# A change to a kernel

A Trainium2 kernel in raw Bass. Each change is traced through the code before it is run; then its result is given, and at the end why.

## The inputs

From the reference program:

~~~python
kernel_name = 'mk_decoder_preln_d1_seqx_r8_1fa57f'
~~~

The reference program's inputs, by name, type and shape:

~~~text
x: float32 [8, 128, 512]
ctx_4096: float32 [8, 128, 512]
mask_BxSxS2_bk0: bool [8, 128, 128]
L0_attn_freqs_cos: float32 [1, 64]
L0_attn_freqs_sin: float32 [1, 64]
L0_attn_wq: float32 [4096, 512]
L0_attn_wk: float32 [1024, 512]
L0_attn_wv: float32 [1024, 512]
L0_attn_wo: float32 [512, 4096]
L0_attn_k_cache: float32 [128, 32, 8, 128]
L0_attn_v_cache: float32 [128, 32, 8, 128]
L0_attn_block_idx: int32 [16]
L0_xattn_position_bias: float32 [32, 128, 128]
L0_xattn_ln_weight: float32 [512]
L0_xattn_w_q: float32 [4096, 512]
L0_xattn_w_k: float32 [4096, 512]
L0_xattn_w_v: float32 [4096, 512]
L0_xattn_w_out: float32 [512, 4096]
L0_ffn_W1: float32 [512, 2048]
L0_ffn_b1: float32 [2048]
L0_ffn_W2: float32 [2048, 512]
L0_ffn_b2: float32 [512]
~~~

## The kernel

This version passes the check below. Parts that the changes do not touch are left out, as marked.

~~~python
from contextlib import ExitStack
import concourse.bass as bass
from concourse import mybir
F32 = mybir.dt.float32
F32R = mybir.dt.float32r
U8 = mybir.dt.uint8
I32 = mybir.dt.int32
ALU = mybir.AluOpType
ACT = mybir.ActivationFunctionType
AX_X = mybir.AxisListType.X
P = 128
B, D = 8, 512
C = D // P
TOK = B * P
HALF = TOK // 2
# ... lines 16 to 22 left out
FF = 4 * D
NF = FF // P
UNITS = 2 * NH
NG = NF // 2
HALF_S = [0, 1, 2, 3, 4, 6, 8, 10]
LATE_S = [5, 7, 9, 11, 12, 13, 14, 15]
# ... lines 29 to 32 left out
def decoder_layer(nc, x, ctxT, mask, fcos, fsin, wq, wk, wv, wo, kc, vc, bidx,
                  xbias, lnw, xwq, xwk, xwv, xwo, w1, b1, w2, b2, out):
    with ExitStack() as ctx:
# ... lines 36 to 39 left out
        def sem(name):
            return ctx.enter_context(nc.semaphore(name))
        xacc = sb(ctx, "xacc", [P, B, D])
        xT_hi, xT_lo = pair(ctx, "xT", [P, C, TOK])
        ident = sb(ctx, "ident", [P, P])
        stats = sb(ctx, "stats", [P, B, 6])
# ... lines 46 to 80 left out
        with ExitStack() as ph:
# ... lines 82 to 92 left out
            xwo_hi, xwo_lo = pair(ph, "xwo", [P, 2, D])
            anykey = sb(ph, "anykey", [P, B])
# ... lines 95 to 98 left out
            with ExitStack() as pro:
                xn2 = sb(pro, "xn2", [P, B, D])
# ... lines 101 to 106 left out
        def at(name, offset, shape, dt=F32):
            return nc.alloc_sbuf_tensor_at(name, shape, dt, offset=offset)
        def pair_at(name, offset, shape):
            size = 4
            for n in shape[1:]:
                size *= n
            return at(name + "_hi", offset, shape, F32R), at(name + "_lo", offset + size, shape, F32R)
        xB_hi, xB_lo = pair_at("xB", 32896, [P, 4, 2, HALF])
        xS_hi, xS_lo = pair_at("xS", 66848, [P, 3, 2, HALF])
        we_raw = at("we_raw", 91424, [P, 2, C, P])
        we_hi, we_lo = pair_at("we", 95520, [P, 3, C, P])
        w2_hi, w2_lo = pair_at("w2", 107808, [P, 2, D])
# ... lines 119 to 125 stand in the diff
        hid = at("hid", 193824, [P, 2, HALF])
        hid_hi, hid_lo = pair_at("hidden", 197920, [P, 2, HALF])
# ... lines 128 to 134 stand in the diff
        hid1_lo = at("hid1_lo", 167200, [P, 2, NF, P], F32R)
        finite = at("finite", 187680, [P, 2, D], I32)
        ysum = at("ysum", 191776, [P, 2, D])
        bank = ctx.enter_context(nc.psum_tensor("bank", [P, 8, 512], F32))
        s_x = [sem(f"x_then_w2again_in{b}") for b in range(B)]
        s_rope_in, s_idx_in = sem("rope_in"), sem("idx_in")
        s_kcache, s_vcache = sem("kcache_in"), sem("vcache_in")
        s_kvraw = [sem(f"kvraw_in{i}") for i in range(2)]
        s_ident = sem("ident_made")
        s_dve, s_pool = sem("dve_chain"), sem("pool_chain")
        L = {}
        for p in (1, 2, 3):
            for e in ("stat", "sqrt", "xn", "tr", "hi", "lo"):
                L[p, e] = sem(f"ln{p}_{e}")
        s_rope = sem("rope_made")
        s_kvhi, s_kvlo, s_kvmm, s_knew, s_ktr, s_kvev = (sem(n) for n in (
            "kv_hi_made", "kv_lo_made", "kv_product", "knew_roped", "knew_transposed", "kv_evacuated"))
        s_wqraw = [sem(f"wqraw_in{i}") for i in range(2)]
        s_woraw = [sem(f"woraw_in{i}") for i in range(2)]
        s_xl, s_factor = sem("centred_weighted"), sem("factors_made")
        a_rot1, c_r1, c_s1 = sem("a_rot_products"), sem("c_reciprocal"), sem("c_score_hi")
        a = {n: sem("a_" + n) for n in (
            "Khi", "Klo", "Vhi", "Vlo", "rot", "wqhi", "wqlo", "wohi", "wolo", "S", "max", "exp", "tr",
            "pThi", "pTlo", "pv", "oThi", "oTlo", "q", "qhi", "qlo", "rinv", "wo", "y")}
        s_ctx, s_mask, s_lnw = [sem(f"ctx_in{i}") for i in range(2)], sem("mask_in"), sem("lnw_in")
        s_xb = sem("residual_and_bias")
        s_chi, s_clo, s_neg, s_any = sem("ctx_hi_made"), sem("ctx_lo_made"), sem("negmask_made"), sem("anykey_made")
        s_xraw = {n: [sem(f"x{n}raw_in{i}") for i in range(2)] for n in ("q", "k", "o", "bias")}
        s_xvraw = sem("xvraw_in")
        LAST1 = 4 * UNITS
        c = {n: sem("c_" + n) for n in (
            "qwhi", "qwlo", "kwhi", "kwlo", "vwhi", "vwlo", "owhi", "owlo", "comb", "S", "score", "max", "exp",
            "tr", "pThi", "pTlo", "pv", "ohi", "osum", "oThi", "oTlo", "q", "qhi", "qlo", "k", "khi", "klo", "v", "vhi", "vlo",
            "rinv", "wo", "y", "res")}
        s_weraw = [sem(f"weraw_in{i}") for i in range(2)]
        s_wlraw = sem("wlraw_in")
        s_w2raw = [sem(f"w2raw_in{i}") for i in range(2)]
        s_b, s_b1 = sem("b2_in"), sem("b1_in")
        f_after = {"P1": "q", "P2": "qhi", "P3": "qlo", "P4": "rinv", "P5": "oThi", "P6": "oTlo", "P7": "pv",
                   "p1": "wqhi", "u2": "wqlo", "u4": "wohi", "c12": "wolo", "c22": "rot",
                   "c11": "wo", "u3": "y", "c21": "Khi", "g12": "Klo", "g22": "Vhi", "hid": "Vlo",
                   "S0": "S", "S": "max", "T": "exp", "xf": "tr", "Thi": "pThi", "Tlo": "pTlo"}
        a_total = {"q": UNITS, "qhi": UNITS, "qlo": UNITS, "rinv": UNITS, "oThi": UNITS, "oTlo": UNITS, "pv": UNITS,
                   "wqhi": NH, "wqlo": NH, "wohi": NH, "wolo": NH, "rot": NH,
                   "Khi": NH // 2, "Klo": NH // 2, "Vhi": NH // 2, "Vlo": NH // 2, "S": LAST1, "wo": LAST1, "y": LAST1, "max": LAST1, "exp": LAST1,
                   "tr": KT * UNITS, "pThi": KT * UNITS, "pTlo": KT * UNITS}
        f = {n: sem("f_" + n) for n in (
            "wehi", "welo", "wlhi", "wllo", "w2hi", "w2lo",
            "hhi", "hlo", "y0", "ahi", "alo", "alo2", "g1hi", "g1lo", "y1", "sum", "finite", "fin")}
        f0 = {n: 0 for n in f}
        for n, was in f_after.items():
            f[n], f0[n] = a[was], a_total[was]
        s_out = sem("out_written")
# ... lines 188 to 195 left out
        E_bank = [bank[:, i, :] for i in range(2)]
# ... lines 197 to 201 left out
        def p4_bank(g):
            return L_bank if g < NG - 1 else E_bank[0]
# ... lines 204 to 209 left out
        def _(sp):
# ... lines 211 to 213 left out
            for b in range(4):
                sp.dma_start(xacc[:, b, :], x[b]).then_inc(s_x[b], 16)
            for h in range(2):
                sp.dma_start(wq_raw[:, h], wq[h]).then_inc(s_wqraw[h], 16)
            for b in range(4, B):
                sp.dma_start(xacc[:, b, :], x[b]).then_inc(s_x[b], 16)
# ... lines 220 to 258 left out
            for ch in range(C):
# ... lines 260 to 262 left out
                elif ch >= 2:
                    sp.wait_ge(s_clo, ch - 1)
                sp.dma_start(c_raw[:, ch % 2, :], ctxT[:, ch, :]).then_inc(s_ctx[ch % 2], 16)
            sp.wait_ge(a["S"], LAST1)
# ... lines 267 to 270 left out
            for h in range(2):
                sp.dma_start(bias_sb[:, h], xbias[h]).then_inc(s_xraw["bias"][h], 16)
            sp.dma_start(xwk_raw[:, 1], xwk[1]).then_inc(s_xraw["k"][1], 16)
            sp.dma_start(xwq_raw[:, 1], xwq[1]).then_inc(s_xraw["q"][1], 16)
            sp.wait_ge(a["wo"], LAST1)
# ... lines 276 to 280 left out
            def c_load(it, u):
# ... lines 282 to 285 left out
                if not static or h + 2 < NH:
# ... lines 287 to 293 left out
                    sp.dma_start(bias_sb[:, hp], xbias[bass.ds(h + 2, 1)].rearrange("a p n -> (a p) n"))\
                      .then_inc(s_xraw["bias"][hp], 16)
# ... lines 296 to 308 left out
            def early(g):
                if g >= 2:
                    sp.wait_ge(f["wehi"], f0["wehi"] + g - 1)
                    sp.wait_ge(f["welo"], f0["welo"] + g - 1)
                sp.dma_start(we_raw[:, g % 2], w1[2 * g]).then_inc(s_weraw[g % 2], 16)
            def second(s_):
                if s_ >= 2:
                    sp.wait_ge(f["w2hi"], f0["w2hi"] + s_ - 1)
# ... lines 317 to 335 stand in the diff
            second(1)
            for n in range(NF):
                sp.dma_start(b1_sb[:, n:n + 1], b1[n]).then_inc(s_b1, 16)
# ... lines 339 to 344 stand in the diff
            second(3)
# ... lines 346 to 362 stand in the diff
                sp.dma_start(out[b], xacc[:, b, :]).then_inc(s_out, 16)
            sp.wait_ge(s_out, 16 * B)
        @block.gpsimd
        def _(pool):
            g = nc.gpsimd
            chain = [0]
            def link(ins):
                chain[0] += 1
                ins.then_inc(s_pool, 1)
                pool.wait_ge(s_pool, chain[0])
            link(g.memset(ident[:, :], 0.0))
# ... lines 374 to 389 left out
            def split_wq(h, hp, loads, first=False):
                rotate(None if first else h, hp, loads).then_inc(a_rot1, 1)
                pool.wait_ge(a_rot1, h + 1)
                g.tensor_tensor(wq_rot[:, :, :], wq_cos[:, :, :], wq_sin[:, :, :], ALU.add).then_inc(a["rot"], 1)
                pool.wait_ge(a["wqhi"], h + 1)
                pool.wait_ge(a["rot"], h + 1)
                g.tensor_tensor(wq_lo[:, hp], wq_rot[:, :, :], wq_hi[:, hp], ALU.subtract).then_inc(a["wqlo"], 1)
            def split_lo(dst, raw, hi, hi_sem, h, lo_sem):
                pool.wait_ge(hi_sem, h + 1)
                g.tensor_tensor(dst, raw, hi, ALU.subtract).then_inc(lo_sem, 1)
# ... lines 400 to 403 left out
            def a_step(it, u):
# ... lines 405 to 409 left out
                if isinstance(h, int) and UNITS - 6 <= it * 8 + u < UNITS - 2:
                    ch = it * 8 + u - (UNITS - 6)
# ... lines 412 to 423 left out
            g.tensor_scalar(negmask[:, :, :], mask_sb[:, :, :], -NEG, NEG, ALU.mult, ALU.add).then_inc(s_neg, 1)
            def bias_mask(n, half, hp, loads):
                pool.wait_ge(s_xraw["bias"][hp], loads)
                g.tensor_tensor(comb[:, half], bias_sb[:, hp].unsqueeze(1).to_broadcast([P, 4, P]),
                                negmask[:, 4 * half:4 * half + 4, :], ALU.add).then_inc(c["comb"], 1)
            pool.wait_ge(s_neg, 1)
            pool.wait_ge(a["wo"], LAST1)
# ... lines 431 to 453 left out
            def early_lo(g):
                pool.wait_ge(f["wehi"], f0["wehi"] + g + 1)
                g_ = g % 3
                nc.gpsimd.tensor_tensor(we_lo[:, g_], we_raw[:, g % 2], we_hi[:, g_], ALU.subtract)\
                  .then_inc(f["welo"], 1)
            def second_lo(s_):
                pool.wait_ge(f["w2hi"], f0["w2hi"] + s_ + 1)
# ... lines 461 to 479 stand in the diff
            early_lo(2)
# ... lines 481 to 507 stand in the diff
            s = nc.scalar
            def copy(dst, src):
                return s.activation(dst, src, ACT.Copy)
            def ln_sqrt(p, cnt):
                tiles = slice(4 * ((cnt - 1) // (2 if p == 2 else 1)), 4 * ((cnt - 1) // (2 if p == 2 else 1)) + 4)
                act.wait_ge(L[p, "stat"], cnt)
                s.activation(nrm[:, 1, tiles], nrm[:, 0, tiles], ACT.Sqrt).then_inc(L[p, "sqrt"], 1)
            def ln_hi(p, half):
                for b in range(4 * half, 4 * half + 4):
                    act.wait_ge(L[p, "tr"], b + 1)
                    copy(xT_hi[:, :, b * P:(b + 1) * P],
                         bank[:, ln_bank(p, b), :].rearrange("p (c n) -> p c n", c=C)).then_inc(L[p, "hi"], 1)
            def ln_scale(half):
                for b in range(4 * half, 4 * half + 4):
                    act.wait_ge(s_xl, b + 1)
                    act.wait_ge(s_factor, half + 1)
                    s.activation(xn2[:, b, :], xn2[:, b, :], ACT.Copy, scale=nrm[:, 6, b:b + 1])\
                     .then_inc(L[2, "xn"], 1)
            def kv_split(m):
# ... lines 527 to 529 left out
                copy(kv_stage[m % 2][0][:, :, :], kv_raw[:, m % 2]).then_inc(s_kvhi, 1)
# ... lines 531 to 540 left out
            def wq_split(h, hp):
                act.wait_ge(a["rot"], h + 1)
                copy(wq_hi[:, hp], wq_rot[:, :, :]).then_inc(a["wqhi"], 1)
            def raw_split(hi, raw, in_sem, loads, out_sem):
                act.wait_ge(in_sem, loads)
                copy(hi, raw).then_inc(out_sem, 1)
            def kv_group(grp, slot):
                act.wait_ge(s_kcache, 16 * TOPK)
                act.wait_ge(s_vcache, 16 * TOPK)
                copy(K_hi[:, slot].rearrange("p (b t) -> p b t", t=BLOCK), K_all[:, :, grp, :]).then_inc(a["Khi"], 1)
                copy(V_hi[:, slot], V_all[:, :, bass.ds(grp * P, P)] if not isinstance(grp, int)
                     else V_all[:, :, grp * P:(grp + 1) * P]).then_inc(a["Vhi"], 1)
            def exps(n, slot, i):
                act.wait_ge(a["max"], 4 * n + i + 1)
                s.activation(prob[:, slot, i, :].rearrange("p (a t) -> p a t", a=2), S_bank[i % 2], ACT.Exp,
                             bias=negmax[:, slot, i:i + 1], scale=1.0,
                             accum_out=rowsum[:, slot, i:i + 1]).then_inc(a["exp"], 1)
            def q_evac(n, k, cnt):
                act.wait_ge(a["q"], cnt)
                copy(q_hi[:, k], M_bank).then_inc(a["qhi"], 1)
# ... lines 561 to 580 left out
            def a_step(it, u):
# ... lines 582 to 611 left out
                if static and UNITS - 6 <= n < UNITS - 2:
                    ch = n - (UNITS - 6)
# ... lines 614 to 629 left out
            def c_exps(n, slot):
                for i in range(4):
                    act.wait_ge(c["max"], n + 1)
                    s.activation(xprob[:, slot, i, :], xscore[:, slot, i, :], ACT.Exp,
                                 bias=negmax[:, slot, i:i + 1], scale=1.0,
# ... lines 635 to 644 left out
            def early_hi(g):
                if g >= 3:
                    act.wait_ge(f["P2"], f0["P2"] + g - 2)
                raw_split(we_hi[:, g % 3], we_raw[:, g % 2], s_weraw[g % 2], 16 * (g // 2 + 1), f["wehi"])
            def second_hi(s_):
                if s_ >= 2:
                    act.wait_ge(f["y0"], f0["y0"] + s_ - 1)
                raw_split(w2_hi[:, s_ % 2], w2_raw[:, s_ % 2], s_w2raw[s_ % 2], 16 * (s_ // 2 + 1), f["w2hi"])
# ... lines 653 to 671 left out
            def c_step(it, u):
# ... lines 673 to 677 left out
                copy(xpT[:, :, 0, :], XT_bank.rearrange("p (t n) -> p t n", t=4)).then_inc(c["pThi"], 1)
# ... lines 679 to 687 left out
                if more2:
                    act.wait_ge(c["q"], n + 3)
                    copy(xq_hi[:, k], XQ_bank).then_inc(c["qhi"], 1)
# ... lines 691 to 693 left out
                copy(xo[:, 0], XO_bank[:, :, 0:P]).then_inc(c["ohi"], 1)
                act.wait_ge(c["osum"], n + 1)
                copy(xoT_hi[:, k].rearrange("p (t n) -> p t n", t=4), xo[:, 1]).then_inc(c["oThi"], 1)
# ... lines 697 to 707 left out
                if static and n == UNITS - 2:
                    early_hi(0)
                    early_hi(1)
                    second_hi(0)
                if static and n == UNITS - 1:
                    early_hi(2)
                    second_hi(1)
            c_step(0, 0)
            with act.Fori(0, 14) as it:
                for u in range(1, 5):
                    c_step(it, u)
            for u in range(1, 8):
                c_step(14, u)
            def late_hi(g):
# ... lines 722 to 728 stand in the diff
                src = bank[:, ln_bank(3, b), :]
                copy(xB_hi[:, 0:2, :, cols], src.rearrange("p (k c n) -> p k c n", k=2, c=2)).then_inc(L[3, "hi"], 1)
                copy(xf[:, 0, :, cols], src.rearrange("p (c n) -> p c n", c=C)).then_inc(f["xf"], 1)
            def x_second(b):
                act.wait_ge(L[3, "tr"], b + 1)
                cols = slice((b - 4) * P, (b - 3) * P)
                src = bank[:, ln_bank(3, b), :].rearrange("p (c n) -> p c n", c=C)
                copy(xB_hi[:, 2, :, cols], src[:, 2:4, :]).then_inc(L[3, "hi"], 1)
                copy(xf[:, 1, :, cols], src).then_inc(f["xf"], 1)
            def t_hi(n, dst, src):
                act.wait_ge(f["T"], f0["T"] + n)
                copy(dst, src).then_inc(f["Thi"], 1)
            def p1_copy(g):
                act.wait_ge(f["P1"], f0["P1"] + g + 1)
                if g >= 5:
                    act.wait_ge(f["u4"], f0["u4"] + g - 4)
                    act.wait_ge(f["u3"], f0["u3"] + g - 4)
                copy(part[:, g % 5], E_bank[0]).then_inc(f["p1"], 1)
            def hidden_first(s_, unit, src):
                s.activation(hid[:, s_ % 2], src, ACT.Gelu_apprx_tanh, bias=b1_sb[:, unit:unit + 1],
                             scale=1.0).then_inc(f["hid"], 1)
                act.wait_ge(f["hid"], f0["hid"] + s_ + 1)
                if s_ >= 2:
                    act.wait_ge(f["y0"], f0["y0"] + s_ - 1)
                copy(hid_hi[:, s_ % 2], hid[:, s_ % 2]).then_inc(f["hhi"], 1)
            def hidden_early(g):
                act.wait_ge(f["c11"], f0["c11"] + g + 1)
# ... lines 756 to 764 stand in the diff
                             scale=1.0).then_inc(f[gone], 1)
            ln_sqrt(3, 1)
            for b in range(4):
# ... lines 768 to 813 stand in the diff
                copy(hid1_hi[:, t_ % 2, 4 * q:4 * q + 4], hid1[:, 4 * q:4 * q + 4, t_ * P:(t_ + 1) * P])\
                    .then_inc(f["g1hi"], 1)
            act.wait_ge(f["wllo"], f0["wllo"] + NG)
            act.wait_ge(f["g22"], f0["g22"] + NG)
            for q in range(4):
                for n in range(4 * q, 4 * q + 4):
# ... lines 820 to 826 left out
        def _(dve):
            v = nc.vector
            chain = [0]
            def link(ins):
                chain[0] += 1
                ins.then_inc(s_dve, 1)
                dve.wait_ge(s_dve, chain[0])
            def newton(p, cnt, sl, dst):
                dve.wait_ge(L[p, "sqrt"], cnt)
                link(v.reciprocal(nrm[:, 2, sl], nrm[:, 1, sl]))
                link(v.tensor_tensor(nrm[:, 3, sl], nrm[:, 2, sl], nrm[:, 2, sl], ALU.mult))
                link(v.tensor_tensor(nrm[:, 4, sl], nrm[:, 3, sl], nrm[:, 0, sl], ALU.mult))
                link(v.tensor_scalar(nrm[:, 3, sl], nrm[:, 4, sl], -0.5, 1.5, ALU.mult, ALU.add))
                link(v.tensor_tensor(nrm[:, dst, sl], nrm[:, 2, sl], nrm[:, 3, sl], ALU.mult))
            def ln_stats(half):
                for b in range(4 * half, 4 * half + 4):
                    last = v.bn_stats(stats[:, b, :], xacc[:, b, :])
                link(last)
            def layernorm(p, xn, half, meanwhile=None):
                sl = slice(4 * half, 4 * half + 4)
                cnt = (2 if p == 2 else 1) * half
                for b in range(4 * half, 4 * half + 4):
                    last = v.bn_aggr(meanvar[:, b, :], stats[:, b, :])
                link(last)
                v.tensor_scalar(nrm[:, 0, sl], meanvar[:, sl, 1], EPS, None, ALU.add).then_inc(L[p, "stat"], 1)
                if p == 2:
                    for b in range(4 * half, 4 * half + 4):
                        v.scalar_tensor_tensor(xn[:, b, :], xacc[:, b, :], meanvar[:, b, 0:1], lnw_sb[:, :],
                                               ALU.subtract, ALU.mult).then_inc(s_xl, 1)
                if meanwhile:
                    meanwhile()
                newton(p, cnt + 1, sl, 5)
                if p == 2:
                    link(v.tensor_tensor(nrm[:, 6, sl], nrm[:, 5, sl], nrm[:, 5, sl], ALU.mult))
                    link(v.tensor_tensor(nrm[:, 6, sl], nrm[:, 6, sl], meanvar[:, sl, 1], ALU.mult))
                    v.tensor_scalar(nrm[:, 0, sl], nrm[:, 6, sl], EPS, None, ALU.add).then_inc(L[p, "stat"], 1)
                    newton(p, cnt + 2, sl, 7)
                    v.tensor_scalar(nrm[:, 8, sl], nrm[:, 5, sl], 1.0, None, ALU.add)
                    v.scalar_tensor_tensor(nrm[:, 9, sl], meanvar[:, sl, 0], -1.0, nrm[:, 5, sl],
                                           ALU.mult, ALU.mult)
                    v.tensor_tensor(nrm[:, 6, sl], nrm[:, 5, sl], nrm[:, 7, sl], ALU.mult).then_inc(s_factor, 1)
                else:
                    for b in range(4 * half, 4 * half + 4):
                        v.tensor_scalar(xn[:, b, :], xacc[:, b, :], meanvar[:, b, 0:1],
                                        nrm[:, 5, b:b + 1], ALU.subtract, ALU.mult).then_inc(L[p, "xn"], 1)
# ... lines 872 to 1015 left out
            def c_step(it, u):
# ... lines 1017 to 1024 left out
                v.tensor_tensor(xpT[:, :, 1, :], XT_bank.rearrange("p (t n) -> p t n", t=4), xpT[:, :, 0, :],
                                ALU.subtract).then_inc(c["pTlo"], 1)
# ... lines 1027 to 1040 left out
                if more2:
                    dve.wait_ge(c["qhi"], n + 3)
                    v.tensor_tensor(xq_lo[:, k], XQ_bank, xq_hi[:, k], ALU.subtract).then_inc(c["qlo"], 1)
# ... lines 1044 to 1050 left out
                v.tensor_tensor(xo[:, 1], XO_bank[:, :, P:2 * P], xo[:, 0], ALU.add)\
# ... lines 1052 to 1055 left out
                v.tensor_tensor(xoT_lo[:, k].rearrange("p (t n) -> p t n", t=4), xo[:, 1],
                                xoT_hi[:, k].rearrange("p (t n) -> p t n", t=4),
                                ALU.subtract).then_inc(c["oTlo"], 1)
# ... lines 1059 to 1064 left out
            dve.wait_ge(c["res"], B)
# ... lines 1066 to 1068 left out
            for u in range(1, 8):
                c_step(14, u)
            dve.wait_ge(c["rinv"], UNITS)
            dve.wait_ge(c["y"], LAST1 - 4)
            ln_stats(0)
            def last_outputs():
                for i in range(4):
# ... lines 1076 to 1091 stand in the diff
                 .then_inc(f["hlo"], 1)
            def x_second_lo(b):
                dve.wait_ge(L[3, "hi"], b + 1)
                dve.wait_ge(f["xf"], f0["xf"] + b + 1)
                cols = slice((b - 4) * P, (b - 3) * P)
                v.tensor_tensor(xB_lo[:, 2, :, cols], xf[:, 1, 2:4, cols],
                                xB_hi[:, 2, :, cols], ALU.subtract).then_inc(L[3, "lo"], 1)
            def t_lo(n, dst, src, hi):
                dve.wait_ge(f["Thi"], f0["Thi"] + n)
                v.tensor_tensor(dst, src, hi, ALU.subtract).then_inc(f["Tlo"], 1)
            def c11(g):
                dve.wait_ge(f["P2"], f0["P2"] + g + 1)
# ... lines 1104 to 1131 stand in the diff
                v.tensor_tensor(part[:, g % 5], p6_bank(g), part[:, g % 5], ALU.add).then_inc(f["u2"], 1)
# ... lines 1133 to 1140 stand in the diff
                dve.wait_ge(f["u2"], f0["u2"] + g + 1)
                if g:
                    dve.wait_ge(f["g12"], f0["g12"] + g)
                v.tensor_tensor(late[:, 1], Z_bank, part[:, g % 5], ALU.add).then_inc(f["u4"], 1)
            def c22(g):
                dve.wait_ge(f["u3"], f0["u3"] + g + 1)
                if g:
                    dve.wait_ge(f["g22"], f0["g22"] + g)
                v.tensor_tensor(late[:, 2], Z_bank, late[:, 0], ALU.add).then_inc(f["c22"], 1)
            def c12(g):
                dve.wait_ge(f["P3"], f0["P3"] + g + 1)
                dve.wait_ge(f["u4"], f0["u4"] + g + 1)
# ... lines 1153 to 1160 stand in the diff
                u3(g)
                c22(g)
                if g + 4 < NG:
                    c11(g + 4)
                    h_lo(HALF_S[g + 4])
                c12(g)
                c21(g)
# ... lines 1168 to 1181 stand in the diff
                cols = slice(t_ * P, (t_ + 1) * P)
                v.tensor_tensor(hid1_lo[:, t_ % 2, 4 * q:4 * q + 4], hid1[:, 4 * q:4 * q + 4, cols],
                                hid1_hi[:, t_ % 2, 4 * q:4 * q + 4], ALU.subtract).then_inc(f["g1lo"], 1)
            def finish(b, y):
                if b >= 2:
                    dve.wait_ge(f["fin"], f0["fin"] + b - 1)
                v.tensor_scalar(finite[:, b % 2], y, 0.0, 0.0, ALU.mult, ALU.is_equal).then_inc(f["finite"], 1)
                if b == 0:
                    dve.wait_ge(s_xb, B)
                v.tensor_tensor(ysum[:, b % 2], y, xacc[:, b, :], ALU.add).then_inc(f["sum"], 1)
                dve.wait_ge(f["finite"], f0["finite"] + b + 1)
                dve.wait_ge(f["sum"], f0["sum"] + b + 1)
                v.copy_predicated(xacc[:, b, :], finite[:, b % 2], ysum[:, b % 2]).then_inc(f["fin"], 1)
# ... lines 1195 to 1201 left out
            dve.wait_ge(f["y0"], f0["y0"] + NF)
# ... lines 1203 to 1216 left out
        def _(pe):
# ... lines 1218 to 1228 left out
            def ln_transpose(p, xn, half):
                for b in range(4 * half, 4 * half + 4):
                    pe.wait_ge(L[p, "xn"], b + 1)
                    if p < 3 and b >= 4:
                        pe.wait_ge(L[p, "lo"], b - 3)
# ... lines 1234 to 1265 left out
            def scores(n, k, ks, i):
                cols = slice(i * P, (i + 1) * P)
# ... lines 1268 to 1365 left out
            def c_scores(n, k):
                pe.wait_ge(c["qlo"], n + 1)
                pe.wait_ge(c["klo"], n + 1)
                for i in range(4):
                    cols = slice(i * P, (i + 1) * P)
# ... lines 1371 to 1491 left out
            def p1(g):
                pe.wait_ge(f["welo"], f0["welo"] + g + 1)
                if g:
                    pe.wait_ge(f["p1"], f0["p1"] + g)
                product(E_bank[0], early_w(g, 0), xb(0)).then_inc(f["P1"], 1)
            def p2(g):
                if g:
                    pe.wait_ge(f["c11"], f0["c11"] + g)
                product(E_bank[1], early_w(g, 1), xb(1)).then_inc(f["P2"], 1)
            def p6(g):
                pe.wait_ge(f["wllo"], f0["wllo"] + g + 1)
                if g == 0:
                    pe.wait_ge(f["Tlo"], f0["Tlo"] + 4)
                elif g < 4:
                    pe.wait_ge(f["c21"], f0["c21"] + g)
                elif g == 4:
                    pe.wait_ge(f["p1"], f0["p1"] + NG)
                elif g == 5:
                    pe.wait_ge(f["c11"], f0["c11"] + NG)
# ... lines 1511 to 1513 left out
            def p5(g):
                if g:
                    pe.wait_ge(f["c12"], f0["c12"] + g)
                product(Z_bank, late_w(g, 1), xb(3)).then_inc(f["P5"], 1)
            def p7(g):
                if g < 4:
                    pe.wait_ge(f["u2"], f0["u2"] + g + 1)
                else:
                    pe.wait_ge(f["c21"], f0["c21"] + g)
                product(L_bank, late_w(g, 3), xs(1)).then_inc(f["P7"], 1)
            def p3(g):
                if g < NG - 1:
                    pe.wait_ge(f["c22"], f0["c22"] + g + 1)
                else:
                    pe.wait_ge(f["u3"], f0["u3"] + NG)
                product(p3_bank(g), late_w(g, 4), xb(2)).then_inc(f["P3"], 1)
            def p4(g):
                if g < NG - 1:
                    pe.wait_ge(f["u3"], f0["u3"] + g + 1)
                else:
                    pe.wait_ge(f["u2"], f0["u2"] + g)
                product(p4_bank(g), late_w(g, 0), xs(2)).then_inc(f["P4"], 1)
            def y0(s_, tiles):
                if 0 in tiles:
                    pe.wait_ge(f["hlo"], f0["hlo"] + s_ + 1)
                    pe.wait_ge(f["w2lo"], f0["w2lo"] + s_ + 1)
                for i in tiles:
                    last = mm3(Y_bank[i], [z[:, s_ % 2, i * P:(i + 1) * P] for z in (hid_hi, hid_lo)],
                               [z[:, s_ % 2, :] for z in (w2_hi, w2_lo)], s_ == 0, s_ == NF - 1)
# ... lines 1543 to 1564 stand in the diff
            for g in range(4):
                fill = 3 if g == 0 else LATE_S[g - 1]
                p6(g)
                y0(fill, FIRST)
                p5(g)
                p1(g + 4)
                p7(g)
                p2(g + 4)
                p3(g)
                y0(fill, LAST)
                p4(g)
                y0(HALF_S[g + 4], EVERY)
# ... lines 1577 to 1592 stand in the diff
            pe.wait_ge(f["u2"], f0["u2"] + NG)
            pe.wait_ge(f["c12"], f0["c12"] + NG)
            pe.wait_ge(f["c21"], f0["c21"] + NG)
            for t_ in range(4):
                for n in range(NF):
                    if n % 4 == 0:
                        pe.wait_ge(f["g1lo"], f0["g1lo"] + 4 * t_ + n // 4 + 1)
                    if t_ == 0:
                        if n % 3 == 2:
                            pe.wait_ge(f["alo2"], f0["alo2"] + n // 3 + 1)
                        else:
                            pe.wait_ge(f["alo"], f0["alo"] + n - n // 3 + 1)
                    last = mm3(Y1_bank[t_], [z[:, t_ % 2, n, :] for z in (hid1_hi, hid1_lo)],
                               [z[:, n, :] for z in (w2all_hi, w2all_lo)], n == 0, n == NF - 1)
                last.then_inc(f["y1"], 1)
def layouts(i):
# ... lines 1609 to 1612 left out
    def four_heads(w):
        return w.reshape(2, D, C, P).transpose(0, 3, 2, 1)
# ... lines 1615 to 1654 left out
~~~

## The check

Each version is built for the chip and then run in the instruction-level simulator with its race detector on. The run must end, and the outputs must be finite and agree with the reference within bounds. A version can fail by a data race, a semaphore race, a deadlock, NaN or inf, wrong values, a read of memory that it has not written, or a refusal by the build. The simulator fills memory that was never written with NaN and refuses most reads of bytes that still belong to an earlier tile.

## Change 1, to the kernel above

~~~diff
--- before.py
+++ after.py
@@ -119,7 +119,7 @@
         xn3 = at("xn3", 116000, [P, B, D])
         xf = at("xf", 132384, [P, 2, C, HALF])
         hid1 = at("hid1", 116000, [P, NF, HALF])
-        wl_f = at("wl_f", 148768, [P, 8, 2, P])
+        wl_f = [at("wl_f0", 148768, [P, 8, 2, P]), at("wl_f1", 214304, [P, 8, 2, P])]
         wl_hi, wl_lo = pair_at("wl", 156960, [P, 2, 5, 2, P])
         part = at("part", 177440, [P, 5, HALF])
         late = at("late", 187680, [P, 3, HALF])
@@ -128,7 +128,7 @@
         w2_raw = at("w2_raw", 224608, [P, 2, D])
         b1_sb = at("b1_sb", 228704, [P, NF])
         b2_sb = at("b2_sb", 222560, [P, D])
-        w2_again = at("w2_again", 206112, [P, 8, D])
+        w2_again = at("w2_again", 206112, [P, 4, D])
         w2all_hi = at("w2all_hi", 32896, [P, NF, D], F32R)
         w2all_lo = at("w2all_lo", 66848, [P, NF, D], F32R)
         hid1_hi = at("hid1_hi", 148768, [P, 2, NF, P], F32R)
@@ -317,19 +317,19 @@
                     sp.wait_ge(f["w2lo"], f0["w2lo"] + s_ - 1)
                 sp.dma_start(w2_raw[:, s_ % 2], w2[Y_ORDER[s_]]).then_inc(s_w2raw[s_ % 2], 16)
             def late_weights(g):
-                if g:
-                    sp.wait_ge(f["wlhi"], f0["wlhi"] + g)
-                    sp.wait_ge(f["wllo"], f0["wllo"] + g)
-                sp.dma_start(wl_f[:, 0:4].rearrange("p (a s) c n -> p a (s c) n", a=2),
+                if g >= 2:
+                    sp.wait_ge(f["wlhi"], f0["wlhi"] + g - 1)
+                    sp.wait_ge(f["wllo"], f0["wllo"] + g - 1)
+                sp.dma_start(wl_f[g % 2][:, 0:4].rearrange("p (a s) c n -> p a (s c) n", a=2),
                              w1[2 * g:2 * g + 2].rearrange("a p c n -> p a c n")).then_inc(s_wlraw, 16)
             def again(n):
-                if n >= 8:
-                    sp.wait_ge(f["ahi"], f0["ahi"] + n - 7)
-                    if (n - 8) % 3 == 2:
-                        sp.wait_ge(f["alo2"], f0["alo2"] + (n - 8) // 3 + 1)
+                if n >= 4:
+                    sp.wait_ge(f["ahi"], f0["ahi"] + n - 3)
+                    if (n - 4) % 3 == 2:
+                        sp.wait_ge(f["alo2"], f0["alo2"] + (n - 4) // 3 + 1)
                     else:
-                        sp.wait_ge(f["alo"], f0["alo"] + n - 8 - (n - 8) // 3 + 1)
-                sp.dma_start(w2_again[:, n % 8], w2[n]).then_inc(s_x[n % 8], 16)
+                        sp.wait_ge(f["alo"], f0["alo"] + n - 4 - (n - 4) // 3 + 1)
+                sp.dma_start(w2_again[:, n % 4], w2[n]).then_inc(s_x[n % 4], 16)
             early(0)
             early(1)
             second(0)
@@ -339,6 +339,7 @@
             early(2)
             sp.wait_ge(c["wo"], LAST1)
             late_weights(0)
+            late_weights(1)
             sp.dma_start(b2_sb[:, :], b2.partition_broadcast(P)).then_inc(s_b, 16)
             early(3)
             second(2)
@@ -346,17 +347,17 @@
             early(4)
             second(4)
             for g in range(NG):
-                if g + 1 < NG:
-                    late_weights(g + 1)
+                if g + 2 < NG:
+                    late_weights(g + 2)
                 if g + 5 < NG:
                     early(g + 5)
-                if g < 2:
-                    for n in range(4 * g, 4 * g + 4):
+                if g == 0:
+                    for n in range(4):
                         again(n)
                 for s_ in (5 + 2 * g, 6 + 2 * g) if g < 3 else (8 + g,):
                     if s_ < NF:
                         second(s_)
-            for n in range(8, NF):
+            for n in range(4, NF):
                 again(n)
             for b in range(B):
                 sp.wait_ge(f["fin"], f0["fin"] + b + 1)
@@ -461,19 +462,20 @@
                 g.tensor_tensor(w2_lo[:, s_ % 2], w2_raw[:, s_ % 2], w2_hi[:, s_ % 2], ALU.subtract)\
                  .then_inc(f["w2lo"], 1)
             def late_sums(n):
+                w = wl_f[n % 2]
                 pool.wait_ge(s_wlraw, 16 * (n + 1))
-                if n:
-                    pool.wait_ge(f["wlhi"], f0["wlhi"] + n)
-                    pool.wait_ge(f["wllo"], f0["wllo"] + n)
-                g.tensor_tensor(wl_f[:, 4], wl_f[:, 2], wl_f[:, 3], ALU.add).then_inc(f["S0"], 1)
-                g.tensor_tensor(wl_f[:, 6], wl_f[:, 0], wl_f[:, 2], ALU.subtract)
+                if n >= 2:
+                    pool.wait_ge(f["wlhi"], f0["wlhi"] + n - 1)
+                    pool.wait_ge(f["wllo"], f0["wllo"] + n - 1)
+                g.tensor_tensor(w[:, 4], w[:, 2], w[:, 3], ALU.add).then_inc(f["S0"], 1)
+                g.tensor_tensor(w[:, 6], w[:, 0], w[:, 2], ALU.subtract)
                 pool.wait_ge(f["S0"], f0["S0"] + 2 * n + 1)
-                g.tensor_tensor(wl_f[:, 5], wl_f[:, 4], wl_f[:, 0], ALU.subtract).then_inc(f["S0"], 1)
+                g.tensor_tensor(w[:, 5], w[:, 4], w[:, 0], ALU.subtract).then_inc(f["S0"], 1)
                 pool.wait_ge(f["S0"], f0["S0"] + 2 * n + 2)
-                g.tensor_tensor(wl_f[:, 7], wl_f[:, 1], wl_f[:, 5], ALU.subtract).then_inc(f["S"], 1)
+                g.tensor_tensor(w[:, 7], w[:, 1], w[:, 5], ALU.subtract).then_inc(f["S"], 1)
             def late_lo(n):
                 pool.wait_ge(f["wlhi"], f0["wlhi"] + n + 1)
-                g.tensor_tensor(wl_lo[:, n % 2], wl_f[:, 3:8], wl_hi[:, n % 2], ALU.subtract).then_inc(f["wllo"], 1)
+                g.tensor_tensor(wl_lo[:, n % 2], wl_f[n % 2][:, 3:8], wl_hi[:, n % 2], ALU.subtract).then_inc(f["wllo"], 1)
             early_lo(0)
             early_lo(1)
             second_lo(0)
@@ -481,27 +483,32 @@
             second_lo(1)
             pool.wait_ge(c["wo"], LAST1)
             late_sums(0)
-            late_lo(0)
+            late_sums(1)
+            pool.wait_ge(s_b, 16)
+            def bias(b):
+                g.tensor_tensor(xacc[:, b, :], xacc[:, b, :], b2_sb[:, :], ALU.add).then_inc(s_xb, 1)
             early_lo(3)
             second_lo(2)
+            early_lo(4)
+            late_lo(0)
             second_lo(3)
-            early_lo(4)
-            pool.wait_ge(s_b, 16)
+            pool.wait_ge(L[3, "xn"], B)
             for n in range(NG):
-                if n + 1 < NG:
-                    late_sums(n + 1)
-                    late_lo(n + 1)
                 if n + 4 < NG:
                     second_lo(HALF_S[n + 4])
                 if n + 5 < NG:
                     early_lo(n + 5)
+                if n + 1 < NG:
+                    late_lo(n + 1)
+                if n + 2 < NG:
+                    late_sums(n + 2)
                 second_lo(LATE_S[n])
-                if n == 0:
-                    pool.wait_ge(L[3, "xn"], B)
-                g.tensor_tensor(xacc[:, n, :], xacc[:, n, :], b2_sb[:, :], ALU.add).then_inc(s_xb, 1)
+                if n < 4:
+                    bias(2 * n)
+                    bias(2 * n + 1)
             for n in range(2, NF, 3):
                 pool.wait_ge(f["ahi"], f0["ahi"] + n + 1)
-                g.tensor_tensor(w2all_lo[:, n], w2_again[:, n % 8], w2all_hi[:, n], ALU.subtract)\
+                g.tensor_tensor(w2all_lo[:, n], w2_again[:, n % 4], w2all_hi[:, n], ALU.subtract)\
                  .then_inc(f["alo2"], 1)
         @block.scalar
         def _(act):
@@ -722,7 +729,7 @@
                 act.wait_ge(f["S"], f0["S"] + g + 1)
                 if g >= 2:
                     act.wait_ge(f["P4"], f0["P4"] + g - 1)
-                copy(wl_hi[:, g % 2], wl_f[:, 3:8]).then_inc(f["wlhi"], 1)
+                copy(wl_hi[:, g % 2], wl_f[g % 2][:, 3:8]).then_inc(f["wlhi"], 1)
             def x_first(b):
                 act.wait_ge(L[3, "tr"], b + 1)
                 cols = slice(b * P, (b + 1) * P)
@@ -756,9 +763,7 @@
                 hidden_first(HALF_S[g], 2 * g, hid[:, HALF_S[g] % 2])
             def hidden_late(g):
                 act.wait_ge(f["c21"], f0["c21"] + g + 1)
-                if LATE_S[g] >= 2:
-                    act.wait_ge(f["hlo"], f0["hlo"] + LATE_S[g] - 1)
-                hidden_first(LATE_S[g], 2 * g + 1, late[:, 0])
+                hidden_first(LATE_S[g], 2 * g + 1, hid[:, LATE_S[g] % 2])
             def hidden_second(g, made, gone, unit, src):
                 act.wait_ge(f[made], f0[made] + g + 1)
                 s.activation(hid1[:, unit], src, ACT.Gelu_apprx_tanh, bias=b1_sb[:, unit:unit + 1],
@@ -768,46 +773,50 @@
                 x_first(b)
             ln_sqrt(3, 2)
             p1_copy(0)
+            early_hi(3)
             p1_copy(1)
             act.wait_ge(s_b1, 16 * NF)
-            hidden_early(0)
-            early_hi(3)
             x_second(4)
             x_second(5)
+            hidden_early(0)
             hidden_early(1)
-            p1_copy(2)
+            early_hi(4)
             x_second(6)
             x_second(7)
+            p1_copy(2)
+            second_hi(2)
+            t_hi(1, xB_hi[:, 3], xf[:, 0, 0:2])
+            hidden_early(2)
             late_hi(0)
-            t_hi(1, xB_hi[:, 3], xf[:, 0, 0:2])
-            second_hi(2)
+            p1_copy(3)
             t_hi(2, xS_hi[:, 0], xf[:, 1, 2:4])
             t_hi(3, xS_hi[:, 1], xf[:, 1, 0:2])
-            p1_copy(3)
+            second_hi(3)
             t_hi(4, xS_hi[:, 2], xf[:, 0, 2:4])
-            hidden_early(2)
-            early_hi(4)
-            second_hi(3)
             hidden_early(3)
             for g in range(NG):
-                if g + 1 < NG:
-                    late_hi(g + 1)
                 if g + 4 < NG:
                     second_hi(HALF_S[g + 4])
                     p1_copy(g + 4)
+                if g + 1 < NG:
+                    late_hi(g + 1)
+                if g + 1 == NG:
+                    second_hi(LATE_S[g])
+                    hidden_late(g)
                 hidden_second(g, "c22", "g22", 2 * g + 1, late[:, 2])
                 if g + 4 < NG:
                     hidden_early(g + 4)
                 if g + 5 < NG:
                     early_hi(g + 5)
                 hidden_second(g, "c12", "g12", 2 * g, late[:, 1])
-                second_hi(LATE_S[g])
-                hidden_late(g)
+                if g + 1 < NG:
+                    second_hi(LATE_S[g])
+                    hidden_late(g)
             def again_hi(n):
-                act.wait_ge(s_x[n % 8], 16 * (n // 8 + 2))
+                act.wait_ge(s_x[n % 4], 16 * (n // 4 + 2))
                 if n == 0:
                     act.wait_ge(f["P4"], f0["P4"] + NG)
-                copy(w2all_hi[:, n], w2_again[:, n % 8]).then_inc(f["ahi"], 1)
+                copy(w2all_hi[:, n], w2_again[:, n % 4]).then_inc(f["ahi"], 1)
             def hid1_split(t_, q):
                 if t_ >= 2:
                     act.wait_ge(f["y1"], f0["y1"] + t_ - 1)
@@ -1076,16 +1085,18 @@
                     accumulate(c, UNITS - 1, 1, 1, i, bank[:, 4 + i, :], None)
             layernorm(3, xn3, 0, meanwhile=last_outputs)
             dve.wait_ge(c["y"], LAST1)
-            ln_stats(1)
-            def x_first_lo():
-                for b in range(4):
-                    dve.wait_ge(L[3, "hi"], b + 1)
-                    dve.wait_ge(f["xf"], f0["xf"] + b + 1)
-                    cols = slice(b * P, (b + 1) * P)
-                    v.tensor_tensor(xB_lo[:, 0:2, :, cols],
-                                    xf[:, 0, :, cols].rearrange("p (k c) n -> p k c n", k=2),
-                                    xB_hi[:, 0:2, :, cols], ALU.subtract).then_inc(L[3, "lo"], 1)
-            layernorm(3, xn3, 1, meanwhile=x_first_lo)
+            def x_first_lo(b):
+                dve.wait_ge(L[3, "hi"], b + 1)
+                dve.wait_ge(f["xf"], f0["xf"] + b + 1)
+                cols = slice(b * P, (b + 1) * P)
+                v.tensor_tensor(xB_lo[:, 0:2, :, cols],
+                                xf[:, 0, :, cols].rearrange("p (k c) n -> p k c n", k=2),
+                                xB_hi[:, 0:2, :, cols], ALU.subtract).then_inc(L[3, "lo"], 1)
+            for b in range(4):
+                last = v.bn_stats(stats[:, 4 + b, :], xacc[:, 4 + b, :])
+                x_first_lo(b)
+            link(last)
+            layernorm(3, xn3, 1)
             def h_lo(s_):
                 dve.wait_ge(f["hhi"], f0["hhi"] + s_ + 1)
                 v.tensor_tensor(hid_lo[:, s_ % 2], hid[:, s_ % 2], hid_hi[:, s_ % 2], ALU.subtract)\
@@ -1104,28 +1115,28 @@
                 dve.wait_ge(f["p1"], f0["p1"] + g + 1)
                 v.tensor_tensor(hid[:, HALF_S[g] % 2], E_bank[1], part[:, g % 5], ALU.add).then_inc(f["c11"], 1)
             c11(0)
+            c11(1)
             x_second_lo(4)
             x_second_lo(5)
             h_lo(0)
-            c11(1)
             x_second_lo(6)
             x_second_lo(7)
+            h_lo(1)
             dve.wait_ge(f["xf"], f0["xf"] + B)
             v.tensor_tensor(xf[:, 0, 0:2], xf[:, 1, 0:2], xf[:, 0, 0:2], ALU.subtract).then_inc(f["T"], 1)
+            c11(2)
             dve.wait_ge(f["T"], f0["T"] + 1)
             link(v.tensor_tensor(xf[:, 1, 0:2], xf[:, 1, 2:4], xf[:, 1, 0:2], ALU.subtract))
             v.tensor_tensor(xf[:, 1, 2:4], xf[:, 1, 2:4], xf[:, 0, 0:2], ALU.subtract).then_inc(f["T"], 2)
+            h_lo(2)
             dve.wait_ge(f["T"], f0["T"] + 3)
             v.tensor_tensor(xf[:, 0, 2:4], xf[:, 0, 2:4], xf[:, 1, 2:4], ALU.subtract).then_inc(f["T"], 1)
+            t_lo(2, xS_lo[:, 0], xf[:, 1, 2:4], xS_hi[:, 0])
+            c11(3)
             t_lo(1, xB_lo[:, 3], xf[:, 0, 0:2], xB_hi[:, 3])
-            h_lo(1)
-            c11(2)
-            t_lo(2, xS_lo[:, 0], xf[:, 1, 2:4], xS_hi[:, 0])
             t_lo(3, xS_lo[:, 1], xf[:, 1, 0:2], xS_hi[:, 1])
+            h_lo(3)
             t_lo(4, xS_lo[:, 2], xf[:, 0, 2:4], xS_hi[:, 2])
-            h_lo(2)
-            c11(3)
-            h_lo(3)
             def u2(g):
                 dve.wait_ge(f["P6"], f0["P6"] + g + 1)
                 dve.wait_ge(f["p1"], f0["p1"] + g + 1)
@@ -1133,8 +1144,6 @@
             def u3(g):
                 dve.wait_ge(f["P7"], f0["P7"] + g + 1)
                 dve.wait_ge(f["u2"], f0["u2"] + g + 1)
-                if g:
-                    dve.wait_ge(f["hid"], f0["hid"] + LATE_S[g - 1] + 1)
                 v.tensor_tensor(late[:, 0], L_bank, part[:, g % 5], ALU.add).then_inc(f["u3"], 1)
             def u4(g):
                 dve.wait_ge(f["P5"], f0["P5"] + g + 1)
@@ -1153,8 +1162,8 @@
                 v.tensor_tensor(late[:, 1], p3_bank(g), late[:, 1], ALU.add).then_inc(f["c12"], 1)
             def c21(g):
                 dve.wait_ge(f["P4"], f0["P4"] + g + 1)
-                dve.wait_ge(f["c22"], f0["c22"] + g + 1)
-                v.tensor_tensor(late[:, 0], p4_bank(g), late[:, 0], ALU.add).then_inc(f["c21"], 1)
+                dve.wait_ge(f["u3"], f0["u3"] + g + 1)
+                v.tensor_tensor(hid[:, LATE_S[g] % 2], p4_bank(g), late[:, 0], ALU.add).then_inc(f["c21"], 1)
             for g in range(NG - 1):
                 u2(g)
                 u4(g)
@@ -1168,14 +1177,14 @@
                 h_lo(LATE_S[g])
             u2(NG - 1)
             u3(NG - 1)
+            c21(NG - 1)
             u4(NG - 1)
             c22(NG - 1)
-            c21(NG - 1)
+            h_lo(LATE_S[NG - 1])
             c12(NG - 1)
-            h_lo(LATE_S[NG - 1])
             def again_lo(n):
                 dve.wait_ge(f["ahi"], f0["ahi"] + n + 1)
-                v.tensor_tensor(w2all_lo[:, n], w2_again[:, n % 8], w2all_hi[:, n], ALU.subtract)\
+                v.tensor_tensor(w2all_lo[:, n], w2_again[:, n % 4], w2all_hi[:, n], ALU.subtract)\
                  .then_inc(f["alo"], 1)
             def hid1_lo_split(t_, q):
                 dve.wait_ge(f["g1hi"], f0["g1hi"] + 4 * t_ + q + 1)
@@ -1543,22 +1552,33 @@
                 if 3 in tiles:
                     last.then_inc(f["y0"], 1)
             FIRST, LAST, EVERY = (0, 1), (2, 3), (0, 1, 2, 3)
-            pe.wait_ge(L[3, "lo"], 4)
-            pe.wait_ge(f["xf"], f0["xf"] + 4)
-            pe.wait_ge(c["y"], LAST1)
-            p1(0)
-            p2(0)
+            def first_products():
+                pe.wait_ge(c["y"], LAST1)
+                pe.wait_ge(f["welo"], f0["welo"] + 1)
+                pe.wait_ge(L[3, "hi"], 4)
+                pe.wait_ge(f["xf"], f0["xf"] + 4)
+                for k in range(2):
+                    for ch in range(2):
+                        t.matmul(E_bank[k], we_hi[:, 0, 2 * k + ch, :], xB_hi[:, k, ch, :], start=ch == 0, stop=False)
+                        t.matmul(E_bank[k], we_lo[:, 0, 2 * k + ch, :], xB_hi[:, k, ch, :], start=False, stop=False)
+                pe.wait_ge(L[3, "lo"], 4)
+                for k in range(2):
+                    for ch in range(2):
+                        last = t.matmul(E_bank[k], we_hi[:, 0, 2 * k + ch, :], xB_lo[:, k, ch, :],
+                                        start=False, stop=ch == 1)
+                    last.then_inc(f["P1"] if k == 0 else f["P2"], 1)
+            first_products()
             p1(1)
+            p2(1)
             transpose_second(4)
             transpose_second(5)
-            p2(1)
             p1(2)
+            y0(0, EVERY)
             transpose_second(6)
             transpose_second(7)
-            y0(0, EVERY)
             p2(2)
+            y0(1, EVERY)
             p1(3)
-            y0(1, EVERY)
             p2(3)
             y0(2, EVERY)
             pe.wait_ge(L[3, "lo"], B)
@@ -1577,16 +1597,16 @@
             p6(4)
             for g in range(4, NG - 1):
                 p5(g)
-                y0(LATE_S[g - 1], FIRST)
                 p7(g)
                 p6(g + 1)
+                y0(LATE_S[g - 1], FIRST)
                 p3(g)
                 y0(LATE_S[g - 1], LAST)
                 p4(g)
             p7(NG - 1)
+            p5(NG - 1)
+            p4(NG - 1)
             y0(LATE_S[NG - 2], FIRST)
-            p4(NG - 1)
-            p5(NG - 1)
             p3(NG - 1)
             y0(LATE_S[NG - 2], LAST)
             y0(NF - 1, EVERY)
~~~

### Trace

1. The diff, hunk by hunk.
- `wl_f` becomes two buffers, at 148768 and 214304; `w2_again` shrinks to 4 slots at 206112.
- SP: `late_weights` uses slot g % 2 and waits one trip later; `again` works modulo 4 on `s_x[0..3]`; `late_weights(1)` is issued directly after `late_weights(0)`.
- Pool: `late_sums`/`late_lo` index `wl_f[n % 2]`; `late_sums(1)` moves ahead; the bias adds are regrouped, two per trip.
- ACT: `late_hi` indexes the slot; `hidden_late` works in place in `hid`; the issue order changes.
- DVE: `x_first_lo` is interleaved with `bn_stats`; `u3` loses its `hid` wait; `c21` writes `hid[:, LATE_S[g] % 2]`; the order around the transforms and in the tail changes.
- PE: `first_products` replaces `p1(0)`, `p2(0)`; `y0(0)` and `y0(1)` move; the tail is reordered.

2. Space. `wl_f1` takes 8·2·128·4 = 8192 bytes, 214304 to 222496, below `b2_sb` at 222560. `w2_again` takes 4·512·4 = 8192, 206112 to 214304, exactly up to `wl_f1`. The hidden pair ends at 197920 + 2·4096 = 206112. No overlap arises among these. Which earlier-phase buffers held 214304 is left out; the write follows `c["wo"]` at `LAST1`.

3. `late_weights`. SP runs `sp.wait_ge(c["wo"], LAST1)`, `late_weights(0)`, `late_weights(1)`. The guard is now `if g >= 2`, so neither call waits for anything. Both DMAs end with `.then_inc(s_wlraw, 16)` on the single semaphore `s_wlraw = sem("wlraw_in")`. Destinations differ: `wl_f[0]` and `wl_f[1]`.

4. Can Pool's first wait be met by the wrong DMA? `late_sums(0)` does `pool.wait_ge(s_wlraw, 16 * (n + 1))`, so 16, then reads `w[:, 2]` and `w[:, 3]` of slot 0. The Trainium skill (DMA: Bandwidth & Descriptors) states that a DMA's 16 are increments from engines finishing independently, and that with two DMAs in flight on one semaphore a wait can pass before the earlier one has fully landed, because the later one's early completions fill the count. Here, for example, 10 from DMA 0 and 6 from DMA 1 make 16. Issue on one SP queue does not help: the same page says completion is not FIFO per issuing engine. No wait separates the two issues.

5. Does anything else hold Pool back? Pool's preceding wait is `c["wo"]`, which also precedes both DMAs. `late_sums(0)` then follows at once. Nothing else orders DMA 0's landing before it. Before the change `late_weights(1)` waited for `wlhi` ≥ 1 and `wllo` ≥ 1, both downstream of the wait for 16, so only one DMA was in flight. The finding stands.

6. Later trips. `late_weights(2)` waits for `wlhi` ≥ 1 and `wllo` ≥ 1, which say nothing of DMA 1 by themselves. Pool issues `late_sums(1)`, with its wait for 32, before `late_lo(0)`, so `wllo` = 1 follows it: total 32 is then all of DMAs 0 and 1. For DMAs 5 and 6: `late_weights(6)` waits for `wllo` ≥ 5 from `late_lo(4)`, but Pool runs `late_lo(4)` before `late_sums(5)` with its wait for 96. So DMAs 5 and 6 can also be in flight together, and 96 can be mixed. The fault repeats.

7. Other sharings of a semaphore. `again(n)`: `s_x[n % 4]` starts at 16 from the x load; n = 0 waits for 32, n = 4 for 48, n = 15 for 80. `again(4)` waits for `ahi` ≥ 1, and that copy follows the wait for 32. One DMA per semaphore is in flight, which closes it. The counts for `alo` also fit: n = 7 refers to 3, needing 3 − 1 + 1 = 3, and the DVE list 0, 1, 3 makes 3 the third.

8. `hid` reuse by `c21`. Is a slot overwritten while still read? On DVE `c21(0)` writes slot 1 (s = 5) after `h_lo(3)`, which waited for `hhi` ≥ 4; `c21(4)` writes slot 0 (s = 12) after `h_lo(10)`; `c21(7)` writes slot 1 (s = 15) after `h_lo(13)`. The ACT reads of s − 2 ended before `hhi`. ACT waits for `c21` at g + 1 before working in place. `late[:, 0]` is now read only by DVE's `c22` and `c21`, both waiting for `u3`, so dropping the `hid` wait in `u3` leaves no ACT reader. Closed.

9. Order on ACT. The `hhi` counts need s in order: 0 to 3 early, then 4, 5, 6, 7, 8, 9, 10, 11, then 12 to 15. In the last trip `hidden_late(7)` moves ahead of `hidden_second`; s = 15 is still last. It needs `c21(7)`, which needs P4 = 8; PE issues `p7`, `p5`, `p4` before `y0(14)`, and DVE's tail runs `c21` before `u4`. No cycle.

10. PE start. `first_products` keeps E banks 0 and 1 as separate groups, each with one `start=True`; P1 and P2 are incremented on each group's last matmul. `y0(0)` needs `h_lo(0)`, after `x_second_lo(5)`, after `transpose_second(5)`, which PE issues earlier. `y0(1)` needs `x_second_lo(7)`, after transposes 6 and 7, also issued earlier. `early_hi(4)` on ACT needs P2 ≥ 2, from `p2(1)`. No cycle. The banks of `transpose_second` are left out.

11. `x_first_lo` interleave. `link(last)` puts its increment on the fourth `bn_stats`, with a later subtract already issued; the wait for `s_dve` still follows that `bn_stats`, and `bn_aggr` comes after it. The Trainium skill does not say anything against an increment on an older instruction.

12. Bias. `bias(b)` follows the waits for `s_b` ≥ 16 and `L[3, "xn"]` ≥ 8; four trips of two give `s_xb` = 8 = B, which `finish` asks for. Closed. The overlays `w2all_hi` on `xB` and `hid1_hi` on `wl` still follow ACT's `c12` ≥ 8 wait, which needs P3 = 8.

13. Weighing. One fault was found, present on every run at the first `late_sums`: the wait for 16 on `s_wlraw` can be met by increments of two unordered DMAs. A data race on `wl_f[0]` follows from it, but the root and the first thing to meet is the ambiguous wait. The forecast is a semaphore race at `s_wlraw`, with the remaining printed changes closing.

Verdict before the run: it fails with a semaphore race (chance of passing: 5 in 100).

### Result

The version failed with a semaphore race.

~~~text
SemaphoreRace: Pool (I-975) waits for semaphore $229 wlraw_in >= 16, which can be met by SP (I-560) (incremented it to 16) and also by SP (I-561) (incremented it to 32): on hardware the wait may pass after either.
~~~

## Trying a fix

Steps 3 to 6 found this fault. I-975 is the Pool wait of `late_sums(0)`, and I-560 and I-561 are the SP loads `late_weights(0)` and `late_weights(1)`, both incrementing `wlraw_in`. Each slot needs its own count. Step 7 leaves `s_x[4]` and `s_x[5]` free, each resting at 16.

~~~diff
--- before.py
+++ after.py
@@ -168,5 +168,5 @@
             "rinv", "wo", "y", "res")}
         s_weraw = [sem(f"weraw_in{i}") for i in range(2)]
-        s_wlraw = sem("wlraw_in")
+        s_wlraw = s_x[4:6]
         s_w2raw = [sem(f"w2raw_in{i}") for i in range(2)]
         s_b, s_b1 = sem("b2_in"), sem("b1_in")
@@ -322,5 +322,5 @@
                     sp.wait_ge(f["wllo"], f0["wllo"] + g - 1)
                 sp.dma_start(wl_f[g % 2][:, 0:4].rearrange("p (a s) c n -> p a (s c) n", a=2),
-                             w1[2 * g:2 * g + 2].rearrange("a p c n -> p a c n")).then_inc(s_wlraw, 16)
+                             w1[2 * g:2 * g + 2].rearrange("a p c n -> p a c n")).then_inc(s_wlraw[g % 2], 16)
             def again(n):
                 if n >= 4:
@@ -464,5 +464,5 @@
             def late_sums(n):
                 w = wl_f[n % 2]
-                pool.wait_ge(s_wlraw, 16 * (n + 1))
+                pool.wait_ge(s_wlraw[n % 2], 16 * (n // 2 + 2))
                 if n >= 2:
                     pool.wait_ge(f["wlhi"], f0["wlhi"] + n - 1)
~~~

Each slot now counts 16 from its x load, then 32, 48, 64 and 80. `late_weights(g)` waits for `wllo` at g - 1, which follows Pool's wait on the slot's previous load, so one load per semaphore is in flight. No semaphore is added. The x loads ended long before `c["wo"]`. The remaining risk is an unprinted late user of `s_x[4]` or `s_x[5]`, or an earlier buffer at 214304 still in use. Chance of passing: 82 in 100.

The patched version passed the check.

The pass confirms that a count per slot removes the race; the patched version was not run on a chip. It cures the fault: both loads stay in flight, now on `s_x[4]` and `s_x[5]`, with no order added and nothing of the change given up. That the x loads "ended long before `c["wo"]`" is likely, but rests on left-out waits. The semaphore's name, `x_then_w2again_in`, no longer describes its use.

## Why change 1 failed

The deciding rule comes from the Trainium skill's page on DMA bandwidth and descriptors: a DMA's 16 counts the completions of separate engines, so a wait for 16 on a semaphore shared by two loads in flight does not prove that the first has landed. Before the change, the second load waited for `wlhi` and `wllo` to reach 1, both downstream of Pool's wait. By that page a chip could read stale `wl_f[0]`, so it would be harmed too (not run).

The trace in hindsight. The forecast was right. Steps 3 to 5 decided it, and they hold. Step 6 names a recurrence, loads 5 and 6 mixing before the wait for 96; the message does not reach it. The patched version still lets loads 5 and 6 overlap, but counts them on separate semaphores, so it lacks that fault. Steps 2 and 10 flag left-out lines: the earlier owners of 214304 and the banks of `transpose_second`. The patched version's pass shows no failure there in the simulator; it settles nothing about the chip.

To carry over. When a load becomes double-buffered and its issue guard is relaxed by a trip, check whether two DMAs can now be in flight on one semaphore while a wait counts fewer than all of them. A wait for the full sum of every load issued so far is sound if no later load on that semaphore can be issued before the wait passes, as with `s_b1` and its 16 * NF. A wait for one load of several in flight is not: give each in-flight slot its own semaphore, with the wait counts recomputed per slot, including whatever a reused semaphore already holds, or wait for the full sum, or hold the later load back as before the change.
